# A change to a kernel

A Trainium2 kernel in raw Bass. Each change is traced through the code before it is run; then its result is given, and at the end why.

## The inputs

The reference program's inputs, by name, type and shape:

~~~text
L0_attn_x: float32 [16, 1024, 256]
L0_attn_Wq: float32 [256, 256]
L0_attn_bq: float32 [256]
L0_attn_Wk: float32 [256, 256]
L0_attn_Wv: float32 [256, 256]
L0_attn_bv: float32 [256]
L0_attn_Wo: float32 [256, 256]
L0_attn_bo: float32 [256]
L0_attn_lna_w: float32 [256]
L0_attn_lnc_w: float32 [16]
L0_attn_lnd_w: float32 [16]
L0_attn_Wlq: float32 [16, 16]
L0_attn_blq: float32 [16]
L0_attn_Wlk: float32 [16, 16]
L0_attn_blk: float32 [16]
L0_attn_Wlv: float32 [16, 16]
L0_attn_blv: float32 [16]
L0_attn_temp: float32 []
L0_attn_threshold: float32 []
L0_attn_factor: float32 []
L0_ffn_W: float32 [256, 256]
L0_ffn_b: float32 [256]
L0_ffn_lora_down: float32 [4, 100]
L0_ffn_lora_up: float32 [50, 4]
L0_ffn_down_aux: float32 [100, 256]
L0_ffn_up_aux: float32 [256, 50]
L1_attn_q_w: float32 [256, 256]
L1_attn_q_b: float32 [256]
L1_attn_kv_w: float32 [256, 512]
L1_attn_kv_b: float32 [512]
L1_attn_o_w: float32 [256, 256]
L1_attn_o_b: float32 [256]
L1_ffn_W_r: float32 [256, 256]
L1_ffn_W_k: float32 [256, 256]
L1_ffn_W_v: float32 [256, 256]
L1_ffn_mu_r: float32 [256]
L1_ffn_mu_k: float32 [256]
~~~

## The kernel

This version passes the check below. Parts that the changes do not touch are left out, as marked.

~~~python
import concourse.bass as bass
from concourse import mybir
from contextlib import ExitStack
FP32 = mybir.dt.float32
BF16 = mybir.dt.bfloat16
FP32R = mybir.dt.float32r
ALU = mybir.AluOpType
ACT = mybir.ActivationFunctionType
AX = mybir.AxisListType
P = 128
B, T, D = 16, 1024, 256
NH, HD = 16, 16
DC = D // P
E0 = 16
RT = B * E0 // P
BPT = P // E0
HPC = P // HD
MS = 512
TPM = MS // P
STEPS = B * T // MS
GH = 4
NG = NH // GH
QT = T // P
# ... lines 24 to 34 stand in the diff
    def __init__(self, eng, sem, base=0):
        self.eng, self.sem, self.base, self.n = eng, sem, base, 0
    def __call__(self, ins):
        self.n += 1
        ins.then_inc(self.sem, 1)
        self.eng.wait_ge(self.sem, self.base + self.n)
def prepare(nc, a, scr):
    ctx = ExitStack()
    with ctx:
        def sb(name, shape, dt=FP32):
            return ctx.enter_context(nc.sbuf_tensor(name, shape, dt))
        def sem(name):
            return ctx.enter_context(nc.semaphore(name))
        NC = B * DC
        W = NC * E0
        ROUNDS = 3
        ident = sb("p_ident", [P, P])
        ones = sb("p_ones", [P, P])
# ... lines 53 to 97 left out
        smax = sb("p_smax", [P, NC])
        ssum = sb("p_ssum", [P, NC])
# ... lines 100 to 105 stand in the diff
        b_raw, b_turned, b_dif, b_o = pair[1], pair[2], bank[5], bank[1]
        b_dev = b_mean
# ... lines 108 to 118 left out
        s_mean_pe, s_cen, s_sq, s_var_pe, s_ve, s_rstd, s_wide, s_dev_pe, s_nrm = (
            [sem(f"p_{w}_{n}") for n in "qk"]
# ... lines 121 to 125 left out
        s_raw_pe = sem("p_raw_pe")
        s_raw = [sem("p_raw_dve"), sem("p_raw_act")]
# ... lines 128 to 133 stand in the diff
        whole = lambda bk: bk[:, 0:RT * D].rearrange("p (r n) -> p r n", r=RT)
# ... lines 135 to 150 left out
        def _(sp):
            for b in range(B):
                at = b % BPT * E0
                if b % 2 == 0:
                    sp.dma_start(x[at:at + E0, b // BPT, :], a["x"][b, 0:E0, :]).then_inc(s_xin, 16)
            for dst, src in first_sp:
# ... lines 157 to 167 stand in the diff
            pool.memset(neghalf[:, :, :], -0.5).then_inc(s_const, 1)
# ... lines 169 to 182 left out
            for it in range(ROUNDS):
# ... lines 184 to 189 stand in the diff
            avgm = avg[:, :, :].rearrange("p h d -> p (h d)")
# ... lines 191 to 202 left out
            def variance(n, it):
                pe.wait_ge(s_sq[n], it + 1)
                for c in range(W // P):
                    mm = pe.matmul(b_var[n][:, c * HPC:(c + 1) * HPC], sq[n][:, c * P:(c + 1) * P], avgh[:, :],
                                   start=True, stop=True)
                mm.then_inc(s_var_pe[n], 1)
            def deviation(n, it):
                pe.wait_ge(s_wide[n], it + 1)
                for c in range(W // P):
                    mm = pe.transpose(b_dev[n][:, c * P:(c + 1) * P],
                                      wide[n][:, c, :, :].rearrange("p h d -> p (h d)"), ident[:, :])
                mm.then_inc(s_dev_pe[n], 1)
            def products(rows, spread):
                for c in range(NC):
                    at = 32 * (c % 4)
                    mm = pe.matmul(b_raw[at:at + 32, c // 4 * P:(c // 4 + 1) * P], rows[:, c * E0:c * E0 + 2 * E0],
                                   spread[:, c, :, :].rearrange("p h n -> p (h n)"), start=True, stop=True)
                return mm
            def turn_back(copied):
                for half in range(2):
                    pe.wait_ge(s_raw[half], copied)
                for c in range(NC // 4):
                    mm = pe.transpose(b_turned[:, c * P:(c + 1) * P], raw[:, c // 4, c % 4 * P:(c % 4 + 1) * P], ident[:, :])
# ... lines 226 to 228 left out
            for k in range(DC):
                for r in range(RT):
                    at = (k * RT + r) * P
                    mm = pe.transpose(b_x[:, at:at + P], xn[:, r, k * P:(k + 1) * P], ident[:, :])
# ... lines 233 to 236 left out
            for n in (1, 0, 2):
                for k in range(DC):
                    for c in range(DC):
                        mm = pe.matmul(b_lat[n][:, k * RT * P:(k + 1) * RT * P], wqkv[:, n, c, k * P:(k + 1) * P],
# ... lines 241 to 502 left out
def project(nc, a, scr):
    ctx = ExitStack()
    with ctx:
        def sb(name, shape, dt=FP32):
            return ctx.enter_context(nc.sbuf_tensor(name, shape, dt))
        def sem(name):
            return ctx.enter_context(nc.semaphore(name))
        ident = sb("j_ident", [P, P])
# ... lines 511 to 534 left out
        x1s = [sb(f"j_x1s{i}", [P, DC, MS], FP32R) for i in range(2)]
        mix = sb("j_mix", [P, 2, DC, MS])
# ... lines 537 to 543 stand in the diff
        ksq = [sb(f"j_ksq{i}", [P, DC, MS], FP32R) for i in range(2)]
# ... lines 545 to 547 left out
        bank = [ctx.enter_context(nc.psum_tensor(f"j_b{i}", [P, 2 * 512], FP32)) for i in range(4)]
        s_w = sem("j_weights")
        s_set = sem("j_set")
# ... lines 551 to 561 left out
        s_wh = sem("j_w_hi_done")
# ... lines 563 to 570 stand in the diff
        s_kv, s_ffn, s_xo, s_res = sem("j_kv_pe"), sem("j_ffn_ready"), sem("j_xo_ready"), sem("j_res_ready")
        s_q_out, s_k_out = sem("j_q_stored"), [sem(f"j_k_stored{i}") for i in range(2)]
# ... lines 573 to 575 left out
        s_xbias = sem("j_xbias")
# ... lines 577 to 583 stand in the diff
        every = lambda t, n=TPM: t.rearrange("p (o n) -> p o n", o=1).to_broadcast([P, n, D])
        block = ctx.enter_context(nc.Block())
        lo = [(ident[:, :], a["ident"])]
        stage = [full[:, i // DC, i % DC, :].rearrange("p (k n) -> p k n", k=DC) for i in range(4)]
        stage += [rest[:, i // DC, i % DC, :].rearrange("p (k n) -> p k n", k=DC) for i in range(3)]
        lo += [(stage[i], src.rearrange("(k p) n -> p k n", p=P)) for i, src in enumerate(
            (scr["w0"], a["q_w"], a["kv_w"][:, 0:D], a["kv_w"][:, D:2 * D], a["WrT"], a["WkkT"], a["WvvT"]))]
# ... lines 591 to 598 left out
        def _(sp):
            sp.dma_start(x[:, 0, :, :], xt[0]).then_inc(s_x[0], 16)
            for dst, src in lo[1::2]:
                sp.dma_start(dst, src).then_inc(s_w, 16)
            sp.dma_start(x[:, 1, :, :], xt[1]).then_inc(s_x[1], 16)
# ... lines 604 to 611 stand in the diff
                sp.dma_start(res_d[m], res[:, half, :, :]).then_inc(s_res_out[half], 16)
            def step(b, half, first, more):
# ... lines 614 to 624 left out
                store_parts(0, 0, b, half, m + 1, s_q_out)
            step(0, 0, True, True)
            step(0, 1, False, True)
            with sp.Fori(1, B - 1) as b:
                for half in range(2):
                    step(b, half, False, True)
# ... lines 631 to 639 stand in the diff
        def _(pe):
            def turn(bk, src):
                for k in range(DC):
                    for t in range(TPM):
                        at = k * MS + t * P
                        mm = pe.transpose(bk[:, at:at + P], src[:, t, k * P:(k + 1) * P], ident[:, :])
                return mm
            TERMS = [(k, x, y) for k in range(DC) for x, y in ((0, 0), (0, 1), (1, 0))]
            def by_token(bk, src, weight):
                for t in range(TPM):
                    for n, (k, x, y) in enumerate(TERMS):
                        mm = pe.matmul(bk[:, t * D:(t + 1) * D], src[x][:, k, t * P:(t + 1) * P], weight[y][:, k, :],
                                       start=(n == 0), stop=(n == len(TERMS) - 1))
                return mm
            def by_dim(bk, src, weight):
                for c in range(DC):
                    for n, (k, y, x) in enumerate(TERMS):
                        mm = pe.matmul(bk[:, c * MS:(c + 1) * MS], weight[y][:, k, c * P:(c + 1) * P], src[x][:, k, :],
# ... lines 658 to 697 left out
            pe.wait_ge(s_set, N_SET)
# ... lines 699 to 708 left out
            step(STEPS - 2, 0, False, True)
            step(STEPS - 1, 1, False, False)
            pe.wait_ge(s_ksl, STEPS)
            by_token(bank[3], ksq, w["wvv"]).then_inc(s_kv, 1)
        @block.scalar
# ... lines 714 to 722 stand in the diff
                    act.wait_ge(s_kk if i == 1 else s_r, m)
                nc.scalar.copy(mixs[0][:, i, :, :], mix[:, i, :, :]).then_inc(s_mixh[i], 1)
            def step(m, b, half, first, more):
                own, other = bank[2 + half], bank[3 - half]
                act.wait_ge(s_t2, m + 1)
                nc.scalar.copy(x1s[0][:, :, :], chunks(bank[0]))
                nc.scalar.copy(x1T[:, half, :, 1:MS + 1], chunks(bank[0])).then_inc(s_x1T, 1)
                if more:
                    act.wait_ge(s_t1, m + 2)
                    act.wait_ge(s_f0, m + 1)
                    nc.scalar.copy(xT[0][:, :, :], chunks(bank[1])).then_inc(s_xT, 1)
                act.wait_ge(s_x1T, m + 1)
                if half == 1:
                    nc.scalar.copy(x1T[:, 1, :, 0:1], x1T[:, 0, :, MS:MS + 1]).then_inc(s_xmu, 1)
                for i in (1, 0):
                    if not first:
                        act.wait_ge(s_mixl[i], m)
# ... lines 740 to 752 stand in the diff
                i.then_inc(s_full[0], 1)
# ... lines 754 to 773 stand in the diff
                    act.wait_ge(s_ksq, m)
# ... lines 775 to 783 left out
                nc.scalar.activation(gate[:, :, :], rows(other), ACT.Tanh, scale=0.5).then_inc(s_tanh, 1)
            for dst, src in lo[0::2]:
                act.dma_start(dst, src).then_inc(s_w, 16)
            act.wait_ge(s_w, n_w)
            flat4 = lambda t: t.rearrange("p a k n -> p (a k n)")
            nc.scalar.copy(flat4(w_hi[:, 0:4, :, :]), flat4(full[:, :, :, :])).then_inc(s_wh, 1)
            nc.scalar.copy(flat4(w_hi[:, 4:6, :, :]), flat4(rest[:, :, :, :])[:, 0:2 * DC * D]).then_inc(s_wh, 1)
            nc.scalar.activation(w_hi[:, 6, :, :].rearrange("p k n -> p (k n)"),
                                 flat4(rest[:, :, :, :])[:, 2 * DC * D:3 * DC * D], ACT.Copy, scale=0.5).then_inc(s_wh, 1)
            act.wait_ge(s_set, N_SET)
            act.wait_ge(s_t1, 1)
            nc.scalar.copy(xT[0][:, :, :], chunks(bank[1])).then_inc(s_xT, 1)
            step(0, 0, 0, True, True)
            step(1, 0, 1, False, True)
            with act.Fori(1, B - 1) as b:
                for half in range(2):
# ... lines 800 to 806 stand in the diff
            STEP_LINKS, PRO_LINKS = 4, 6
# ... lines 808 to 821 left out
            def layer0(m, half, link, first=False, meanwhile=None):
# ... lines 823 to 826 left out
                V.tensor_tensor(x1[:, half, :, :], rows(bank[2 + half]), x[:, half, :, :], ALU.add).then_inc(s_x1, 1)
# ... lines 828 to 853 left out
            def step(m, b, half, base, more, norm):
                static = isinstance(m, int)
                first = static and m == 0
# ... lines 857 to 904 left out
            V.scalar_tensor_tensor(w_lo[:, 6, :, :].rearrange("p k n -> p (k n)"),
                                   flat4(rest[:, :, :, :])[:, 2 * DC * D:3 * DC * D], 0.5,
                                   w_hi[:, 6, :, :].rearrange("p k n -> p (k n)").bitcast(FP32),
                                   ALU.mult, ALU.subtract).then_inc(s_set, 1)
            V.tensor_scalar(qbias[:, :], qbias[:, :], HD ** -0.5, None, ALU.mult).then_inc(s_set, 1)
            V.tensor_scalar(omu[:, :, :], mu[:, :, :], -1.0, 1.0, ALU.mult, ALU.add).then_inc(s_set, 1)
            V.tensor_tensor(bias0[:, 0, :], bias0[:, 0, :], bias0[:, 1, :], ALU.add).then_inc(s_set, 1)
            dve.wait_ge(s_set, N_SET)
            dve.wait_ge(s_xT, 1)
            V.tensor_tensor(xT[1][:, :, :], chunks(bank[1]), xT[0][:, :, :].bitcast(FP32),
                            ALU.subtract).then_inc(s_xTl, 1)
# ... lines 916 to 927 left out
        def _(pool):
            pool.memset(neghalf[:, :], -0.5).then_inc(s_neg, 1)
            pool.memset(v[:, :, :, :, HD:VW], 1.0).then_inc(s_set, 1)
            pool.memset(x1T[:, 0, :, 0:1], 0.0).then_inc(s_set, 1)
# ... lines 932 to 937 left out
            def with_bias(m, b, half):
                pool.wait_ge(s_xn, m + 1)
                if half == 0:
                    pool.tensor_tensor(x[:, half, :, :], x[:, half, :, :], every(bias0[:, 0, :]), ALU.add).then_inc(s_xbias, 1)
                    pool.wait_ge(s_xbias, b + 1)
                    pool.wait_ge(s_att, 16 * (b + 1))
# ... lines 944 to 975 stand in the diff
                if norm:
# ... lines 977 to 979 left out
            pool.wait_ge(s_set, N_SET)
# ... lines 981 to 986 left out
            with pool.Fori(1, B - 1) as b:
                for half in range(2):
# ... lines 989 to 995 stand in the diff
    key_side = [(j, 0, P * j, half - P * j) for j in range(QT // 2)]
    key_side += [(j, 1, max(half, P * j), T - max(half, P * j)) for j in range(QT)]
    return key_side
KEY_QUADS = quads()
NQ = len(KEY_QUADS)
def per_bank(n):
    return 512 // n if n in (128, 256) else 1
def max_units():
# ... lines 1004 to 1008 left out
    for i in range(QT):
        for k0 in range(0, (i + 1) * P, 512):
            w = min(512, (i + 1) * P - k0)
            units += (packed if w <= 256 else wide)(i, k0, w)
    return units
# ... lines 1014 to 1029 stand in the diff
    out = []
    for t in range(GROUPS):
        b, g = divmod(t, NG)
        for x, (r, h0) in enumerate(PIECES):
            out.append((t + at[x], "exp", t, x))
        for r in range(NQ):
# ... lines 1036 to 1059 left out
def attend(nc, a, scr, out):
    ctx = ExitStack()
    with ctx:
        def sb(name, shape, dt=FP32):
            return ctx.enter_context(nc.sbuf_tensor(name, shape, dt))
        def sem(name):
            return ctx.enter_context(nc.semaphore(name))
        ident = sb("t_ident", [P, P])
# ... lines 1068 to 1084 stand in the diff
        yT = sb("t_yT", [P, DC, T])
        res = sb("t_res", [P, QT, D])
        o = sb("t_o", [P, QT, D])
# ... lines 1088 to 1094 stand in the diff
        s_qk = [sem(f"t_qk_in{g}") for g in range(NG)]
        s_vin = [sem(f"t_v_in{g}") for g in range(NG)]
        s_a = sem("t_a_pe")
        s_au = sem("t_a_used")
# ... lines 1099 to 1105 left out
        s_mp = sem("t_split_step")
        s_mw = sem("t_mrows_written")
        s_m = [sem(f"t_m_in{g}") for g in range(NG)]
        s_res = sem("t_res_in")
        s_out = sem("t_out_stored")
        PLAN = plan()
        SLOT = [e for e in PLAN if e[0] in ("max", "rows", "norm", "turn", "out")]
        number = {e: n for n, e in enumerate(SLOT)}
        used = [sum(e[0] != "turn" for e in SLOT[:n + 1]) for n in range(len(SLOT))]
# ... lines 1115 to 1166 stand in the diff
                    load_k(sp, b + 1, g)
                    load_v(b + 1, g)
                if what == "residual":
                    if t > 0:
                        sp.wait_ge(s_au, used[number["out", t - 1, 1]])
                    sp.dma_start(res[:, :, :], resd[t]).then_inc(s_res, 16)
                if what == "store":
                    sp.wait_ge(s_au, used[number["out", t, 1]])
                    sp.dma_start(outd[t], o[:, :, :]).then_inc(s_out, 16)
            sp.wait_ge(s_out, 16 * B)
        @block.tensor
        def _(pe):
            def free_slot(n):
# ... lines 1180 to 1183 left out
                else:
                    pe.wait_ge(s_au, used[n - 2])
            def largest(t, u, n):
                i, k0, w, parts = MAX_UNITS[u]
                b, g = divmod(t, NG)
# ... lines 1189 to 1211 stand in the diff
                for x in range(4):
                    mm = pe.transpose(apair[n % 2][:, 0, x * P:(x + 1) * P], yu[:, c, x * P:(x + 1) * P], ident[:, :])
                mm.then_inc(s_a, 1)
            def by_channel(b, k, n):
                pe.wait_ge(s_au, used[number["norm", NG * b + NG - 1, 1]])
                free_slot(n)
                for t in range(QT):
                    mm = pe.transpose(apair[n % 2][:, t // 4, t % 4 * P:(t % 4 + 1) * P],
                                      y[:, b % 2, t, k * P:(k + 1) * P], ident[:, :])
                mm.then_inc(s_a, 1)
            def projected(b, half, n):
                pe.wait_ge(s_at, DC * (b + 1))
                free_slot(n)
                for x in range(4):
                    t = 4 * half + x
                    for k in range(DC):
                        mm = pe.matmul(apair[n % 2][:, x // 2, x % 2 * D:(x % 2 + 1) * D], yT[:, k, t * P:(t + 1) * P],
# ... lines 1229 to 1248 stand in the diff
                b, g = divmod(t, NG)
# ... lines 1250 to 1257 left out
                for h in range(GH):
                    mm = pe.matmul(ybank[32 * h:32 * h + 32, q0 - 512 * c:q0 - 512 * c + w],
                                   v[g][:, j, h * VW:h * VW + 32], prob[:, (NQ * t + r) % 3, h, 0:w],
                                   start=(j == 0), stop=(j == (QT // 2 if c == 0 else QT) - 1))
                mm.then_inc(s_pv, 1)
            pe.wait_ge(s_c0, 16 * 4)
            pe.wait_ge(s_set, 5)
# ... lines 1265 to 1278 left out
                    weigh(t, x)
# ... lines 1280 to 1292 stand in the diff
                act.wait_ge(s_pv, NQ * t + (4 if c == 0 else NQ))
                if t > 0:
                    act.wait_ge(s_a, number["norm", t - 1, c] + 1)
                nc.scalar.copy(yu[:, c, :], ybank[:, :]).then_inc(s_yu, 1)
            def turned_y(b, k):
                n = number["turn", b, k]
# ... lines 1299 to 1309 stand in the diff
                if what == "exp":
                    exponent(t, x)
                elif what == "copy":
# ... lines 1313 to 1316 left out
        def _(dve):
            V = nc.vector
            def largest(t, u, n):
                i, k0, w, parts = MAX_UNITS[u]
                z, bk = t % 2, apair[n % 2]
                if u == 0 and t > 1:
                    dve.wait_ge(s_mp, SPLITS * (t - 1))
                dve.wait_ge(s_a, n + 1)
                if i < QT // 2:
                    dst = mx[:, z, :, :, i]
# ... lines 1327 to 1336 stand in the diff
                                    mx2[:, z, 0, :, :, :].rearrange("p s x i -> p (s x) i"),
                                    mx2[:, z, 1, :, :, :].rearrange("p s x i -> p (s x) i"), ALU.min).then_inc(s_mx, 1)
            def lifted(t, n):
# ... lines 1340 to 1346 stand in the diff
                piece = apair[n % 2][:, 0, :].rearrange("p (t h n) -> p t h n", t=4, h=GH)
                V.reciprocal(rec[:, c, :, :], piece[:, :, :, HD]).then_inc(s_mx, 1)
                dve.wait_ge(s_mx, done["norm", t, c])
                V.tensor_tensor(
                    y[:, b % 2, 4 * c:4 * c + 4, g * GH * HD:(g + 1) * GH * HD].rearrange("p t (h d) -> p t h d", d=HD),
                    piece[:, :, :, 0:HD],
                    rec[:, c, :, :].rearrange("p t (h o) -> p t h o", o=1).to_broadcast([P, 4, GH, HD]),
                    ALU.mult).then_inc(s_au, 1)
            def summed(b, half, n):
                dve.wait_ge(s_a, n + 1)
                if half == 0:
                    dve.wait_ge(s_res, 16 * (b + 1))
                    if b > 0:
                        dve.wait_ge(s_out, 16 * b)
                V.tensor_tensor(o[:, 4 * half:4 * half + 4, :].rearrange("p t n -> p (t n)"),
                                apair[n % 2][:, :, :].rearrange("p x n -> p (x n)"),
                                res[:, 4 * half:4 * half + 4, :].rearrange("p t n -> p (t n)"), ALU.add).then_inc(s_au, 1)
            dve.wait_ge(s_set, 4)
            for g in range(NG):
                i = V.memset(v[g][:, :, GH * VW:VPAD], 0.0)
            i.then_inc(s_set, 1)
            for what, t, x in PLAN:
                if what == "max":
                    largest(t, x, number[what, t, x])
                elif what == "rows":
# ... lines 1372 to 1375 left out
                    summed(t, x, number[what, t, x])
# ... lines 1377 to 1391 stand in the diff
                pool.affine_select(piece, piece, [[0, GH], [1, P]], ALU.is_ge, zero, base=0,
# ... lines 1393 to 1409 stand in the diff
                elif what == "split":
                    split(t)
def kernel(**inputs):
# ... lines 1413 to 1418 left out
        array = np.ascontiguousarray(array)
# ... lines 1420 to 1428 left out
    for name, of in turned.items():
        give(name, np.asarray(inputs[of]).T)
    for name, of in plain.items():
# ... lines 1432 to 1453 left out
    k_pos = np.stack([t - t % 8, t % 8, np.full(T, 8)]).astype(bf16)
    slope = np.broadcast_to(head[:, None] / NH, (NH, T))
    q_pos = np.stack([slope, slope, -head[:, None] * (t // P)[None, :]]).astype(bf16)
# ... lines 1457 to 1460 left out
        return nc.dram_tensor(name, shape, dt, kind="Internal").ap()
    scr = {"w0": scratch("scr_w0", (D, D)), "attn0": scratch("scr_attn0", (B * E0, D)),
           "qs": scratch("scr_q", (3, B, D, T), BF16), "ks": scratch("scr_k", (3, B, D, T), BF16),
           "v": scratch("scr_v", (B, T, NH * VW)), "res": scratch("scr_res", (B, T, D)),
           "m": scratch("scr_m", (NG, 3 * GH * QT, P), BF16)}
# ... lines 1466 to 1471 left out
~~~

## The check

Each version is built for the chip and then run in the instruction-level simulator with its race detector on. The run must end, and the outputs must be finite and agree with the reference within bounds. A version can fail by a data race, a semaphore race, a deadlock, NaN or inf, wrong values, a read of memory that it has not written, or a refusal by the build. The simulator fills memory that was never written with NaN and refuses most reads of bytes that still belong to an earlier tile.

## Change 1, to the kernel above

~~~diff
--- before.py
+++ after.py
@@ -24,11 +24,6 @@
 VW = HD + 1
 VPAD = GH * VW + 32 - VW
 NPOS = 3
-NSLOT = 6
-KA = NPOS + NSLOT * HD
-KB = KA + 3
-Q_PART = [0, 0, 0, 1, 1, 2]
-K_PART = [0, 1, 2, 0, 1, 0]
 EPS = 1e-5
 BIG = -1e30
 class Chain:
@@ -100,6 +95,8 @@
         ai = [sb(f"p_ai{i}", [P, W]) for i in range(ROUNDS)]
         dif = sb("p_dif", [P, W])
         dsum = sb("p_dsum", [P, 8])
+        pos = [sb(f"p_pos{i}", [P, NPOS * n * T // P], BF16) for i, n in enumerate((NH, GH))]
+        posf = [sb(f"p_posf{i}", [P, NPOS * n * T // P]) for i, n in enumerate((NH, GH))]
         pair = [ctx.enter_context(nc.psum_tensor(f"p_b{i}", [P, 1024], FP32)) for i in range(4)]
         bank = [pair[i // 2][:, i % 2 * 512:(i % 2 + 1) * 512] for i in range(8)]
         b_lora, b_x, b_lat, b_mean, b_var = bank[0], bank[1], bank[2:5], bank[5:7], bank[0:2]
@@ -128,6 +125,10 @@
         s_dif, s_dif_pe, s_conv, s_sel = (sem(f"p_{n}") for n in ("dif_ready", "dif_pe", "conv", "sel"))
         s_o_pe, s_o, s_out = sem("p_o_pe"), sem("p_o"), sem("p_stored")
         s_link = sem("p_dve_link")
+        s_pos = sem("p_positions")
+        scr["qpos"] = nc.dram_tensor("scr_qpos", (NPOS, NH, T), FP32, kind="Internal").ap()
+        scr["kpos"] = nc.dram_tensor("scr_kpos", (NPOS, GH, T), FP32, kind="Internal").ap()
+        flat_pos = lambda t: t.rearrange("a h (o n) -> (a h o) n", n=8).rearrange("(p m) n -> p (m n)", p=P)
         groups = lambda t: t.rearrange("p (c n) -> p c n", n=E0)
         turned = b_turned[:, :].rearrange("p (c n) -> p c n", n=2 * E0)[:, :, 0:E0]
         col = lambda t: t.rearrange("p (h o) -> p h o", o=1)
@@ -157,11 +158,16 @@
                 sp.dma_start(dst, src).then_inc(s_in, 16)
             for dst, src in late:
                 sp.dma_start(dst, src).then_inc(s_late, 16)
+            for i, name in enumerate(("q_pos", "k_pos")):
+                sp.dma_start(pos[i][:, :], flat_pos(a[name])).then_inc(s_pos, 16)
+            for i, name in enumerate(("qpos", "kpos")):
+                sp.wait_ge(s_pos, 32 + i + 1)
+                sp.dma_start(flat_pos(scr[name]), posf[i][:, :]).then_inc(s_out, 16)
             sp.wait_ge(s_lora, 3)
             sp.dma_start(scr["w0"].rearrange("(k p) n -> p k n", p=P), wt[:, :, :]).then_inc(s_out, 16)
             sp.wait_ge(s_o, 1)
             sp.dma_start(scr["attn0"].rearrange("(r p) n -> p r n", p=P), xn[:, :, :]).then_inc(s_out, 16)
-            sp.wait_ge(s_out, 32)
+            sp.wait_ge(s_out, 64)
         @block.gpsimd
         def _(pool):
             pool.memset(ones[:, :], 1.0).then_inc(s_const, 1)
@@ -184,6 +190,9 @@
                 power(0, it)
                 if it + 1 < ROUNDS:
                     power(1, it + 1)
+            pool.wait_ge(s_pos, 32)
+            for i in range(2):
+                pool.tensor_copy(posf[i][:, :], pos[i][:, :]).then_inc(s_pos, 1)
         @block.tensor
         def _(pe):
             bdm = bd[:, :, :, :].rearrange("p n h d -> p n (h d)")
@@ -537,7 +546,7 @@
         mixs = [sb(f"j_mixs{i}", [P, 2, DC, MS], FP32R) for i in range(2)]
         full = sb("j_full", [P, 2, DC, MS])
         rest = sb("j_rest", [P, 2, DC, MS])
-        part = sb("j_part", [P, 3, 3, DC, MS], BF16)
+        part = sb("j_part", [P, 3, 2, DC, MS], FP32R)
         v = sb("j_v", [P, 2, TPM, NH, VW])
         kact = sb("j_kact", [P, DC, MS])
         kfull = sb("j_kfull", [P, DC, MS])
@@ -563,8 +572,7 @@
         s_neg = sem("j_neghalf_set")
         s_q, s_full = sem("j_q_pe"), [sem("j_q_full"), sem("j_k_full")]
         s_k = sem("j_k_pe")
-        s_hi, s_res1 = [sem("j_q_hi"), sem("j_k_hi")], [sem("j_q_res1"), sem("j_k_res1")]
-        s_mid, s_lo = [sem("j_q_mid"), sem("j_k_mid")], [sem("j_q_lo"), sem("j_k_lo")]
+        s_hi, s_lo = [sem("j_q_hi"), sem("j_k_hi")], [sem("j_q_lo"), sem("j_k_lo")]
         s_v, s_vb = sem("j_v_pe"), sem("j_v_ready")
         s_kk, s_relu, s_ksq = sem("j_kk_pe"), sem("j_relu"), sem("j_ksq")
         s_r, s_tanh = sem("j_r_pe"), sem("j_tanh")
@@ -577,7 +585,9 @@
         xt = a["x"].rearrange("b (h t p) c -> (b h) p t c", p=P, t=TPM)
         res_d = scr["res"].rearrange("b (h t p) c -> (b h) p t c", p=P, t=TPM)
         v_d = scr["v"].rearrange("b (h t p) c -> (b h) p t c", p=P, t=TPM)
-        part_d = [scr[n].rearrange("s b (k p) t -> b s p k t", p=P) for n in ("qs", "ks")]
+        for n in ("qf", "kf"):
+            scr[n] = nc.dram_tensor("scr_" + n, (2, B, D, T), FP32, kind="Internal").ap()
+        part_d = [scr[n].rearrange("s b (k p) t -> b s p k t", p=P) for n in ("qf", "kf")]
         att_d = scr["attn0"].rearrange("(b t) n -> b t n", t=E0)
         rows = lambda bk: bk[:, :].rearrange("p (t n) -> p t n", t=TPM)
         chunks = lambda bk: bk[:, :].rearrange("p (k n) -> p k n", k=DC)
@@ -604,8 +614,9 @@
             sp.dma_start(att[:, :], att_d[0]).then_inc(s_att, 16)
             def store_parts(n, slot, b, half, done, s_out):
                 sp.wait_ge(s_lo[n], done)
-                for s in range(3):
-                    sp.dma_start(part_d[n][b, s][:, :, half * MS:(half + 1) * MS], part[:, slot, s, :, :]).then_inc(s_out, 16)
+                for s in range(2):
+                    sp.dma_start(part_d[n][b, s][:, :, half * MS:(half + 1) * MS],
+                                 part[:, slot, s, :, :].bitcast(FP32)).then_inc(s_out, 16)
             def store_late(m, b, half):
                 store_parts(1, 1 + half, b, half, m + 1, s_k_out[half])
                 sp.wait_ge(s_res, m + 1)
@@ -631,9 +642,9 @@
             for half in range(2):
                 step(B - 1, half, False, False)
             store_late(STEPS - 1, B - 1, 1)
-            sp.wait_ge(s_q_out, 48 * STEPS)
+            sp.wait_ge(s_q_out, 32 * STEPS)
             for n in range(2):
-                sp.wait_ge(s_k_out[n], 48 * B)
+                sp.wait_ge(s_k_out[n], 32 * B)
                 sp.wait_ge(s_v_out[n], 16 * B)
                 sp.wait_ge(s_res_out[n], 16 * B)
         @block.tensor
@@ -714,9 +725,6 @@
         def _(act):
             def high_part(n, slot):
                 nc.scalar.copy(part[:, slot, 0, :, :], full[:, n, :, :]).then_inc(s_hi[n], 1)
-            def middle_part(n, slot, m):
-                act.wait_ge(s_res1[n], m + 1)
-                nc.scalar.copy(part[:, slot, 1, :, :], rest[:, n, :, :]).then_inc(s_mid[n], 1)
             def mix_high(i, m, first):
                 act.wait_ge(s_mix[i], m + 1)
                 if not first:
@@ -740,13 +748,10 @@
                     for k in range(DC):
                         nc.scalar.activation(mix[:, i, k, :], x1T[:, half, k, 1:MS + 1], ACT.Copy,
                                              scale=mu[:, i, k:k + 1]).then_inc(s_xmu, 1)
-                if not first:
-                    middle_part(1, 2 - half, m - 1)
                 mix_high(1, m, first)
                 act.wait_ge(s_q, m + 1)
                 if not first:
-                    act.wait_ge(s_res1[0], m)
-                    act.wait_ge(s_hi[0], m)
+                    act.wait_ge(s_lo[0], m)
                 for k in range(DC):
                     i = nc.scalar.activation(full[:, 0, k, :], own[:, k * MS:(k + 1) * MS], ACT.Identity,
                                              bias=qbias[:, k:k + 1], scale=HD ** -0.5)
@@ -754,20 +759,18 @@
                 mix_high(0, m, first)
                 act.wait_ge(s_full[0], m + 1)
                 if not first:
-                    act.wait_ge(s_q_out, 48 * m)
+                    act.wait_ge(s_q_out, 32 * m)
                 high_part(0, 0)
                 act.wait_ge(s_k, m + 1)
                 if not first:
-                    act.wait_ge(s_res1[1], m)
-                    act.wait_ge(s_hi[1], m)
+                    act.wait_ge(s_lo[1], m)
                 for k in range(DC):
                     i = nc.scalar.activation(full[:, 1, k, :], bank[0][:, k * MS:(k + 1) * MS], ACT.Identity,
                                              bias=kbias[:, k:k + 1])
                 i.then_inc(s_full[1], 1)
-                middle_part(0, 0, m)
                 act.wait_ge(s_full[1], m + 1)
                 if not (isinstance(b, int) and b == 0):
-                    act.wait_ge(s_k_out[half], 48 * b)
+                    act.wait_ge(s_k_out[half], 32 * b)
                 high_part(1, 1 + half)
                 act.wait_ge(s_kk, m + 1)
                 if not first:
@@ -800,7 +803,6 @@
                     step(2 * b + half, b, half, False, True)
             step(STEPS - 2, B - 1, 0, False, True)
             step(STEPS - 1, B - 1, 1, False, False)
-            middle_part(1, 2, STEPS - 1)
         @block.vector
         def _(dve):
             V = nc.vector
@@ -944,32 +946,23 @@
                     pool.tensor_tensor(x[0:E0, half, 0, :], x[0:E0, half, 0, :], att[:, :], ALU.add).then_inc(s_xb, 1)
                 else:
                     pool.tensor_tensor(x[:, half, :, :], x[:, half, :, :], every(bias0[:, 0, :]), ALU.add).then_inc(s_xb, 1)
-            def remainder(n, slot, m):
+            def low_part(n, slot, m):
                 pool.wait_ge(s_hi[n], m + 1)
-                pool.tensor_tensor(rest[:, n, :, :], full[:, n, :, :], part[:, slot, 0, :, :],
-                                   ALU.subtract).then_inc(s_res1[n], 1)
-            def low_part(n, slot, m):
-                pool.wait_ge(s_mid[n], m + 1)
-                pool.tensor_tensor(part[:, slot, 2, :, :], rest[:, n, :, :], part[:, slot, 1, :, :],
+                pool.tensor_tensor(part[:, slot, 1, :, :], full[:, n, :, :], part[:, slot, 0, :, :].bitcast(FP32),
                                    ALU.subtract).then_inc(s_lo[n], 1)
             def add_ffn(m, half):
                 pool.wait_ge(s_xo, m + 1)
                 pool.wait_ge(s_ffn, m + 1)
                 pool.tensor_tensor(res[:, half, :, :], res[:, half, :, :], ffn[:, :, :], ALU.add).then_inc(s_res, 1)
             def step(m, b, half, first, more, norm):
-                remainder(0, 0, m)
                 if more:
                     rs1(m + 1)
-                if not first:
-                    low_part(1, 2 - half, m - 1)
+                low_part(0, 0, m)
                 if not first:
                     add_ffn(m - 1, 1 - half)
                 if norm:
                     rs0(m + 2)
-                low_part(0, 0, m)
-                if not first:
-                    pool.wait_ge(s_lo[1], m)
-                remainder(1, 1 + half, m)
+                low_part(1, 1 + half, m)
                 if not (isinstance(b, int) and b == 0):
                     pool.wait_ge(s_res_out[half], 16 * b)
                 pool.tensor_tensor(res[:, half, :, :], x1[:, half, :, :], every(obias[:, :]), ALU.add).then_inc(s_xo, 1)
@@ -989,7 +982,6 @@
                     step(2 * b + half, b, half, False, True, True)
             step(STEPS - 2, B - 1, 0, False, True, False)
             step(STEPS - 1, B - 1, 1, False, False, False)
-            low_part(1, 2, STEPS - 1)
             add_ffn(STEPS - 1, 1)
 def quads():
     half = T // 2
@@ -1014,16 +1006,24 @@
 MAX_UNITS = max_units()
 NU = len(MAX_UNITS)
 GROUPS = NG * B
-PIECES = [(r, h0) for r in range(NQ) for h0 in range(0, GH, per_bank(KEY_QUADS[r][3]))]
+PIECES = []
+for _r, _q in enumerate(KEY_QUADS):
+    PIECES += [(_r, [h]) for h in range(GH)] if _q[3] > 256 else [(_r, [x, x + 2]) for x in range(2)]
 NP_ = len(PIECES)
 FIRST_PIECE = [min(x for x, p in enumerate(PIECES) if p[0] == r) for r in range(NQ)] + [NP_]
 DIAGONAL = [r for r, (j, c, q0, w) in enumerate(KEY_QUADS) if q0 == j * P]
 LEAD = 1.5
 SUB = 16
 NSUB = P // SUB - 1
+HALF = P // 2
+TERMS = ((0, 0), (0, 1), (1, 0))
+KD = len(TERMS) * HD
+KA = KD + NPOS
+KB = KA + 2
 KM = KB + NSUB
+LARGE = -2.0 ** 100
 def plan():
-    columns = [per_bank(KEY_QUADS[r][3]) * KEY_QUADS[r][3] for r, h0 in PIECES]
+    columns = [len(hs) * KEY_QUADS[r][3] for r, hs in PIECES]
     at = [sum(columns[:x]) / sum(columns) for x in range(NP_ + 1)]
     load = [len(u[3]) * u[2] + 130 for u in MAX_UNITS]
     when = [sum(load[:u]) / sum(load) for u in range(NU)]
@@ -1068,17 +1068,17 @@
         identb = sb("t_identb", [P, P], BF16)
         amask = sb("t_amask", [P, P], BF16)
         blocks = sb("t_blocks", [NSUB, P])
-        blockb = sb("t_blockb", [NSUB, P], BF16)
+        before = sb("t_before", [NSUB, P])
+        ones = sb("t_ones", [2, T])
         ow = sb("t_ow", [P, DC, D])
-        q_op = [sb(f"t_q{g}", [P, GH, T], BF16) for g in range(NG)]
-        k_op = [sb(f"t_k{g}", [P, GH, T], BF16) for g in range(NG)]
+        q_op = [sb(f"t_q{g}", [P, GH // 2, T], FP32R) for g in range(NG)]
+        k_op = [sb(f"t_k{g}", [P, GH // 2, T], FP32R) for g in range(NG)]
         v = [sb(f"t_v{g}", [P, QT, VPAD], FP32) for g in range(NG)]
         prob = sb("t_prob", [P, 3, GH, 512])
         mx = sb("t_mx", [P, 2, 2, 2, QT])
         mx2 = sb("t_mx2", [P, 2, 2, 2, 2, QT // 2])
-        mrest = sb("t_mrest", [P, 2, GH * QT])
-        mpart = sb("t_mpart", [P, 3, GH * QT], BF16)
-        mrows = sb("t_mrows", [3 * GH * QT, P], BF16)
+        mpart = sb("t_mpart", [P, 2, 2, 2 * QT], FP32R)
+        mrows = sb("t_mrows", [2 * GH * QT, P])
         yu = sb("t_yu", [P, 2, 512])
         rec = sb("t_rec", [P, 2, 4, GH])
         y = sb("t_y", [P, 2, QT, D])
@@ -1088,7 +1088,6 @@
         apair = [ctx.enter_context(nc.psum_tensor(f"t_a{i}", [P, 2, 512], FP32)) for i in range(2)]
         bbank = [ctx.enter_context(nc.psum_tensor(f"t_b{i}", [P, 512], FP32)) for i in range(3)]
         ybank = ctx.enter_context(nc.psum_tensor("t_y0", [P, 512], FP32))
-        abf = [t[:, 0, :].bitcast(BF16) for t in apair]
         s_c0 = sem("t_const_in")
         s_c = [sem(f"t_const_in{g}") for g in range(NG)]
         s_set = sem("t_set")
@@ -1115,52 +1114,54 @@
         turned = [sum(e[0] == "turn" for e in SLOT[:n + 1]) for n in range(len(SLOT))]
         small = [e for e in SLOT if e[0] == "norm" or (e[0] == "max" and e[2] == NU - 1)]
         done = {e: n + 1 for n, e in enumerate(small)}
-        LOADS = 2 * NSLOT
-        SPLITS = 4
-        qs = scr["qs"].rearrange("s b (h d) t -> s b d h t", d=HD)
-        ks = scr["ks"].rearrange("s b (h d) t -> s b d h t", d=HD)
+        LOADS = 4 * len(TERMS)
+        SPLITS = 2
+        qs = scr["qf"].rearrange("a b (g s x d) t -> a b g x d s t", g=NG, s=2, x=2)
+        ks = scr["kf"].rearrange("a b (g s x d) t -> a b g x d s t", g=NG, s=2, x=2)
+        qp = scr["qpos"].rearrange("a (g s x) t -> g x a s t", g=NG, x=2)
+        kp = scr["kpos"].rearrange("a (s x) t -> x a s t", x=2)
+        m_d = nc.dram_tensor("scr_m2", (NG, 2, 2 * 2 * QT, P), FP32, kind="Internal").ap()
+        rows = lambda t, x, lo, hi: t[HALF * x + lo:HALF * x + hi, :, :].bitcast(FP32)
         vs = scr["v"].rearrange("b (j p) (g c) -> b g p j c", p=P, g=NG)
         resd = scr["res"].rearrange("b (t p) c -> b p t c", p=P)
         outd = out.rearrange("b (t p) c -> b p t c", p=P)
         def load_q(eng, b, g):
-            for s in range(NSLOT):
-                at = NPOS + s * HD
-                eng.dma_start(q_op[g][at:at + HD, :, :],
-                              qs[Q_PART[s], b][:, g * GH:(g + 1) * GH, :]).then_inc(s_qk[g], 16)
+            for x in range(2):
+                for n, (part, _) in enumerate(TERMS):
+                    eng.dma_start(rows(q_op[g], x, HD * n, HD * n + HD), qs[part, b, g, x]).then_inc(s_qk[g], 16)
         def load_k(eng, b, g):
-            for s in range(NSLOT):
-                at = NPOS + s * HD
-                eng.dma_start(k_op[g][at:at + HD, :, :],
-                              ks[K_PART[s], b][:, g * GH:(g + 1) * GH, :]).then_inc(s_qk[g], 16)
+            for x in range(2):
+                for n, (_, part) in enumerate(TERMS):
+                    eng.dma_start(rows(k_op[g], x, HD * n, HD * n + HD), ks[part, b, g, x]).then_inc(s_qk[g], 16)
         def exps(t, r):
             return NP_ * t + FIRST_PIECE[r + 1]
-        tiles = lambda t: t.rearrange("p (o n) -> p o n", o=1).to_broadcast([NSUB, GH * QT, P])
+        tiles = lambda t: t.rearrange("p (o n) -> p o n", o=1).to_broadcast([NSUB, 2 * QT, P])
         block = ctx.enter_context(nc.Block())
         @block.sync
         def _(sp):
             def load_v(b, g):
                 sp.dma_start(v[g][:, :, 0:GH * VW], vs[b, g]).then_inc(s_vin[g], 16)
             for g in range(NG):
-                sp.dma_start(q_op[g][0:NPOS, :, :], a["q_pos"][:, g * GH:(g + 1) * GH, :]).then_inc(s_c[g], 16)
                 load_q(sp, 0, g)
                 if g == 0:
                     sp.dma_start(identb[:, :], a["identb"]).then_inc(s_c0, 16)
+                    sp.wait_ge(s_set, 4)
+                for x in range(2):
+                    sp.dma_start(rows(q_op[g], x, KB, KM).rearrange("p s (i n) -> p (s i) n", n=P),
+                                 tiles(before[:, :])).then_inc(s_c[g], 16)
+                for x in range(2):
+                    sp.dma_start(rows(q_op[g], x, KD, KA), qp[g, x]).then_inc(s_c[g], 16)
             for g in range(NG):
-                sp.dma_start(q_op[g][KB:KM, :, :].rearrange("p h (i n) -> p (h i) n", n=P),
-                             tiles(a["bmask"][SUB:P:SUB, :])).then_inc(s_c[g], 16)
                 load_v(0, g)
-            sp.wait_ge(s_set, 5)
-            for g in range(NG):
-                sp.dma_start(k_op[g][KB:KM, :, :].rearrange("p h (i n) -> p (h i) n", n=P),
-                             tiles(blockb[:, :])).then_inc(s_c[g], 16)
             for what, t, x in PLAN:
                 b, g = divmod(t, NG)
                 if what == "lift":
                     sp.wait_ge(s_au, used[number["rows", t, 0]])
-                    sp.dma_start(scr["m"][g], mrows[:, :]).then_inc(s_mw, 16)
+                    sp.dma_start(m_d[g].rearrange("x r q -> (x r) q"), mrows[:, :]).then_inc(s_mw, 16)
                     sp.wait_ge(s_mw, 16 * (t + 1))
-                    sp.dma_start(q_op[g][KA:KB, :, :].rearrange("p h t -> p (h t)"),
-                                 scr["m"][g].rearrange("(s n) q -> s (n q)", s=3)).then_inc(s_m[g], 16)
+                    for y in range(2):
+                        sp.dma_start(rows(q_op[g], y, KA, KB).rearrange("a s t -> a (s t)"),
+                                     m_d[g, y].rearrange("(a n) q -> a (n q)", a=2)).then_inc(s_m[g], 16)
                 if what == "load" and b + 1 < B:
                     sp.wait_ge(s_pv, NQ * (t + 1))
                     load_q(sp, b + 1, g)
@@ -1189,23 +1190,27 @@
                 bk = apair[n % 2]
                 if u == 0:
                     if b == 0:
-                        pe.wait_ge(s_c[g], 16 * 5)
+                        pe.wait_ge(s_c[g], 16 * 10)
                     pe.wait_ge(s_qk[g], 16 * LOADS * (b + 1))
                 free_slot(n)
                 diagonal = k0 + w == (i + 1) * P
                 for two in range(0, len(parts), 2):
                     for h, x, at in parts[two:two + 2]:
-                        mm = pe.matmul(bk[:, x, at:at + w], q_op[g][0:KA, h, i * P:(i + 1) * P],
-                                       k_op[g][0:KA, h, k0:k0 + w], start=True, stop=not diagonal)
+                        mm = pe.matmul(bk[:, x, at:at + w], q_op[g][HALF * x:HALF * x + KA, h // 2, i * P:(i + 1) * P],
+                                       k_op[g][HALF * x:HALF * x + KA, h // 2, k0:k0 + w], start=True, stop=not diagonal)
                     if diagonal:
-                        for h, x, at in parts[two:two + 2]:
-                            mm = pe.matmul(bk[:, x, at + w - P:at + w], identb[:, :], amask[:, :], start=False, stop=True)
+                        for swap in range(2):
+                            for h, x, at in parts[two:two + 2]:
+                                lo = HALF * (x ^ swap)
+                                mm = pe.matmul(bk[:, x, at + w - P:at + w], identb[lo:lo + HALF, :], amask[lo:lo + HALF, :],
+                                               start=False, stop=swap == 1)
                 mm.then_inc(s_a, 1)
             def transposed_max(t, n):
                 pe.wait_ge(s_mp, SPLITS * (t + 1))
                 free_slot(n)
-                pe.transpose(abf[n % 2][0:3 * GH * QT, 0:P], mpart[:, :, :].rearrange("p s n -> p (s n)"),
-                             identb[:, :]).then_inc(s_a, 1)
+                pe.transpose(apair[n % 2][0:2 * GH * QT, 0, 0:P],
+                             mpart[:, :, :, :].rearrange("p x a n -> p (x a n)").bitcast(FP32),
+                             ident[:, :]).then_inc(s_a, 1)
             def by_query(t, c, n):
                 pe.wait_ge(s_yu, 2 * t + c + 1)
                 free_slot(n)
@@ -1229,20 +1234,22 @@
                                        ow[:, k, :], start=(k == 0), stop=(k == DC - 1))
                 mm.then_inc(s_a, 1)
             def logits(t, x):
-                r, h0 = PIECES[x]
+                r, heads = PIECES[x]
                 j, c, q0, w = KEY_QUADS[r]
                 b, g = divmod(t, NG)
                 p = NP_ * t + x
                 if x == 0:
-                    pe.wait_ge(s_m[g], 16 * (b + 1))
+                    pe.wait_ge(s_m[g], 32 * (b + 1))
                 if p >= 3:
                     pe.wait_ge(s_e, p - 2)
                 first = P if r in DIAGONAL else 0
-                for s in range(per_bank(w)):
-                    for n, lo, hi in ((KM, 0, first), (KB, first, w)):
+                for n, h in enumerate(heads):
+                    at = HALF * (h % 2)
+                    for deep, lo, hi in ((KM, 0, first), (KB, first, w)):
                         if lo < hi:
-                            mm = pe.matmul(bbank[p % 3][:, s * w + lo:s * w + hi], k_op[g][0:n, h0 + s, j * P:(j + 1) * P],
-                                           q_op[g][0:n, h0 + s, q0 + lo:q0 + hi], start=True, stop=True)
+                            mm = pe.matmul(bbank[p % 3][:, n * w + lo:n * w + hi],
+                                           k_op[g][at:at + deep, h // 2, j * P:(j + 1) * P],
+                                           q_op[g][at:at + deep, h // 2, q0 + lo:q0 + hi], start=True, stop=True)
                 mm.then_inc(s_b, 1)
             def weigh(t, r):
                 j, c, q0, w = KEY_QUADS[r]
@@ -1280,13 +1287,13 @@
         @block.scalar
         def _(act):
             def exponent(t, x):
-                r, h0 = PIECES[x]
-                w = KEY_QUADS[r][3]
-                p, q, m = NP_ * t + x, NQ * t + r, per_bank(w)
+                r, heads = PIECES[x]
+                w, m = KEY_QUADS[r][3], len(heads)
+                p, q = NP_ * t + x, NQ * t + r
                 if x == FIRST_PIECE[r] and q >= 3:
                     act.wait_ge(s_pv, q - 2)
                 act.wait_ge(s_b, p + 1)
-                nc.scalar.activation(prob[:, q % 3, h0:h0 + m, 0:w],
+                nc.scalar.activation(prob[:, q % 3, heads[0]:heads[-1] + 1:2, 0:w],
                                      bbank[p % 3][:, 0:m * w].rearrange("p (h n) -> p h n", h=m),
                                      ACT.Exp).then_inc(s_e, 1)
             def copy_y(t, c):
@@ -1299,11 +1306,16 @@
                 act.wait_ge(s_a, n + 1)
                 nc.scalar.copy(yT[:, k, :].rearrange("p (x n) -> p x n", x=2), apair[n % 2][:, :, :]).then_inc(s_at, 1)
             for g in range(NG):
-                act.dma_start(k_op[g][0:NPOS, :, :], a["k_pos"]).then_inc(s_c[g], 16)
                 load_k(act, 0, g)
                 if g == 0:
                     act.dma_start(amask[:, :], a["amask"]).then_inc(s_c0, 16)
-                act.dma_start(k_op[g][KA:KB, :, :], a["k_one"]).then_inc(s_c[g], 16)
+                    act.wait_ge(s_set, 4)
+                for x in range(2):
+                    act.dma_start(rows(k_op[g], x, KD, KA), kp[x]).then_inc(s_c[g], 16)
+                    act.dma_start(rows(k_op[g], x, KA, KB),
+                                  ones[:, :].rearrange("p (o n) -> p o n", o=1).to_broadcast([2, 2, T])).then_inc(s_c[g], 16)
+                    act.dma_start(rows(k_op[g], x, KB, KM).rearrange("p s (i n) -> p (s i) n", n=P),
+                                  tiles(blocks[:, :])).then_inc(s_c[g], 16)
             act.dma_start(ident[:, :], a["ident"]).then_inc(s_c0, 16)
             act.dma_start(ow[:, :, :], a["o_w"].rearrange("(k p) n -> p k n", p=P)).then_inc(s_c0, 16)
             for what, t, x in PLAN:
@@ -1327,10 +1339,10 @@
                 else:
                     dst = mx2[:, z, k0 // 512, :, :, i - QT // 2]
                 if len(parts) == GH:
-                    V.tensor_reduce(dst.rearrange("p s x -> p x s"), bk[:, :, 0:2 * w].rearrange("p x (s n) -> p x s n", s=2),
+                    V.tensor_reduce(dst, bk[:, :, 0:2 * w].rearrange("p x (s n) -> p x s n", s=2),
                                     AX.X, ALU.max, negate=True).then_inc(s_au, 1)
                 else:
-                    V.tensor_reduce(dst[:, parts[0][0] // 2, :], bk[:, :, 0:w], AX.X, ALU.max, negate=True).then_inc(s_au, 1)
+                    V.tensor_reduce(dst[:, :, parts[0][0] // 2], bk[:, :, 0:w], AX.X, ALU.max, negate=True).then_inc(s_au, 1)
                 if u == NU - 1:
                     dve.wait_ge(s_au, used[n])
                     V.tensor_tensor(mx[:, z, :, :, QT // 2:QT].rearrange("p s x i -> p (s x) i"),
@@ -1340,7 +1352,7 @@
                 dve.wait_ge(s_a, n + 1)
                 if t > 0:
                     dve.wait_ge(s_mw, 16 * t)
-                V.tensor_copy(mrows[:, :], abf[n % 2][0:3 * GH * QT, 0:P]).then_inc(s_au, 1)
+                V.tensor_copy(mrows[:, :], apair[n % 2][0:2 * GH * QT, 0, 0:P]).then_inc(s_au, 1)
             def normal(t, c, n):
                 b, g = divmod(t, NG)
                 dve.wait_ge(s_a, n + 1)
@@ -1377,15 +1389,17 @@
         @block.gpsimd
         def _(pool):
             zero = pool.to_reg(0.0)
-            pool.memset(blocks[:, :], 1.0).then_inc(s_set, 1)
+            pool.memset(blocks[:, :], 1.0)
+            pool.memset(before[:, :], LARGE)
+            pool.memset(ones[:, :], 1.0).then_inc(s_set, 1)
             pool.wait_ge(s_set, 1)
             pool.affine_select(blocks[:, :], blocks[:, :], [[1, P]], ALU.is_ge, zero, base=-SUB,
                                channel_multiplier=-SUB).then_inc(s_set, 1)
-            pool.wait_ge(s_set, 2)
+            pool.affine_select(before[:, :], before[:, :], [[-1, P]], ALU.is_ge, zero, base=SUB - 1,
+                               channel_multiplier=SUB).then_inc(s_set, 1)
+            pool.wait_ge(s_set, 3)
             pool.affine_select(blocks[:, :], blocks[:, :], [[-1, P]], ALU.is_ge, zero, base=2 * SUB - 1,
                                channel_multiplier=SUB).then_inc(s_set, 1)
-            pool.wait_ge(s_set, 3)
-            pool.tensor_copy(blockb[:, :], blocks[:, :]).then_inc(s_set, 1)
             def mask(t, r):
                 pool.wait_ge(s_e, exps(t, r))
                 piece = prob[:, (NQ * t + r) % 3, :, 0:P]
@@ -1393,17 +1407,13 @@
                                    channel_multiplier=-1).then_inc(s_mask, 1)
             def split(t):
                 n = SPLITS * t
-                flat = mx[:, t % 2, :, :, :].rearrange("p s x i -> p (s x i)")
+                flat = mx[:, t % 2, :, :, :].rearrange("p x s i -> p x (s i)")
                 pool.wait_ge(s_mx, done["max", t, NU - 1])
                 if t > 0:
                     pool.wait_ge(s_a, number["rows", t - 1, 0] + 1)
-                pool.tensor_copy(mpart[:, 0, :], flat).then_inc(s_mp, 1)
+                pool.tensor_copy(mpart[:, :, 0, :], flat).then_inc(s_mp, 1)
                 pool.wait_ge(s_mp, n + 1)
-                pool.tensor_tensor(mrest[:, 0, :], flat, mpart[:, 0, :], ALU.subtract).then_inc(s_mp, 1)
-                pool.wait_ge(s_mp, n + 2)
-                pool.tensor_copy(mpart[:, 1, :], mrest[:, 0, :]).then_inc(s_mp, 1)
-                pool.wait_ge(s_mp, n + 3)
-                pool.tensor_tensor(mpart[:, 2, :], mrest[:, 0, :], mpart[:, 1, :], ALU.subtract).then_inc(s_mp, 1)
+                pool.tensor_tensor(mpart[:, :, 1, :], flat, mpart[:, :, 0, :].bitcast(FP32), ALU.subtract).then_inc(s_mp, 1)
             for what, t, x in PLAN:
                 if what == "mask":
                     mask(t, x)
~~~

### Trace

1. The diff, hunk by hunk.
 - Constants: `NSLOT`, `Q_PART`, `K_PART` go. Later `KD = 48`, `KA = 51`, `KB = 53`, `KM = 60`, `HALF = 64`.
 - prepare: `pos`, `posf`, `s_pos`, DRAM `qpos`/`kpos`; two loads, two Pool casts, two stores; final `s_out` 32 to 64.
 - project: `part` becomes `[P, 3, 2, DC, MS]` FP32R; `s_res1`, `s_mid` go; DRAM `qf`/`kf`; store counts 48 to 32; `middle_part` and `remainder` go; Pool order changes.
 - attend tables: `PIECES` as head lists, `plan` columns.
 - attend buffers: `q_op`/`k_op` `[P, 2, T]` FP32R, `before`, `ones`, `mpart`, `mrows`; `abf` goes.
 - attend loads: `s_c` 5 to 10, `LOADS = 12`, `m_d`, two lift loads.
 - attend PE: 64-row operands, split mask matmuls, fp32 transpose.
 - attend ACT, DVE, Pool: stepped `prob` write, `mx` as (x, s), new set-up, `SPLITS = 2`.

2. prepare, shapes. `q_pos` is 3·16·1024; `flat_pos` gives 6144 rows of 8, then 128 by 48·8 = 384, which equals `NPOS*16*T//P`. `k_pos` gives 12·8 = 96. Both match `pos` and `posf`. The Pool copy from BF16 to FP32 is in SBUF, so it is legal there, and the DMAs cast nothing.

3. prepare, order. The two loads bring `s_pos` to 32; Pool waits 32, so both have landed; its copies give 33 and 34, and SP waits 33, then 34. Can a DMA meet the wait for 33? No: no DMA increment remains after 32. Four stores end at 64, matching `sp.wait_ge(s_out, 64)`. SP now waits on Pool before storing `w0`, but every printed SP input load precedes that wait, and the later SP instructions shown are stores. No cycle closes.

4. project, buffers. `part` grows from 18432 to 24576 bytes per partition; the other tiles are partly left out, so the total cannot be formed. ACT writes `part[:, slot, 0]`, Pool writes `part[:, slot, 1]` from `full` and the bitcast high part. The store waits `s_lo[n]`, which Pool raises only after `s_hi[n]`, so both halves are written. Two stores of 16 give 32 per step; 32·STEPS for q and 32·B per k slot match the final waits.

5. project, reuse. At m = 1, ACT overwrites `full[:, 0]` after `s_lo[0] >= 1`, after the Pool read of step 0; that value also implies ACT's own `high_part` finished. `part` slot 0 is rewritten after `s_q_out >= 32`, both stores of step 0. At b = 1, slot `1 + half` waits `s_k_out[half] >= 32`. At m = 31 the same holds with `s_lo >= 31` and `s_q_out >= 992`. `rest` has no more loop writers, so the dropped `pool.wait_ge(s_lo[1], m)` protects nothing.

6. project, deadlock. Pool step m now runs `rs1(m + 1)`, `low_part(0)`, `add_ffn(m - 1)`, `rs0(m + 2)`, `low_part(1)`. Can `rs1(m + 1)` need `low_part(0, m)`? The only printed waiters on `s_lo` are SP's stores and ACT in step m + 1. The old order also placed `rs1(m + 1)` before `low_part(0, m)`. ACT at step m needs `s_lo[0] >= m`, which comes behind `rs1(m)`; the normalised input ACT handles at step m already depends on that. `low_part(1, m - 1)` sits where `remainder(1, m - 1)` sat. The last step produces both low parts itself, so the removed tail calls leave no debt.

7. attend, loads. `load_q` issues 2·3 DMAs and `load_k` 6: 12, equal to `LOADS`. Source `qs[part, b, g, x]` is `[16, 2, 1024]`, equal to its destination rows. Terms fill rows 0–47, positions 48–50, maxima or ones 51–52, block rows 53–59; the second half adds 64 and ends below 124. `s_c[g]` receives 2 + 2 from SP and 6 from ACT, which is 10. Every row up to `KM` has a writer. FP32 views sit on both sides of each DMA, so no cast is requested; the Trainium skill puts casts, a float32r destination among them, on GpSimd, and the bitcast avoids that.

8. attend, set-up. Pool writes `blocks`, `before`, `ones`, with one increment on the last. The skill's warning is that a Pool core may pass another; each core's own partitions stay in order, and the selects use the same partitions. The increment reaches 1 before either select. The values 2, 3, 4 follow in Pool order, and SP and ACT both wait 4. DVE then makes 5, which PE waits for. `before[p, n]` is −2^100 for n < 16(p + 1), and `blocks[p, n]` is 1 for 16(p + 1) ≤ n < 16(p + 2): a query before a key's block gets −2^100 and exponent zero.

9. attend, head layout. The reduction view `p x (s n)` and `parts[..][0] // 2` fix h = 2s + x. `q_op` row half x with index `h // 2` agrees, as does the DRAM split `(g s x d)`. `mx` is now (x, s, i), and both reductions write it in that order.

10. attend, row tiles. The skill warns that different row tiles must not write one PSUM bank at once. The first pair writes tile 0 to bank 0 and tile 1 to bank 1. With `swap = 0` the same pairing repeats. With `swap = 1`, tile 1 writes bank 0. Can it overlap tile 0's write to bank 0? It must follow tile 1's write to bank 1, issued after tile 0's equal-length bank 0 write, and the skill has matmuls start and complete in program order. The next pair reverses through the same staggering. This is close but ordered by the printed sequence; the two 64-row products add to the whole mask. `start=True` of the second pair clears bits only after the first pair's accumulation is issued in full.

11. attend, logits. A piece holds `[h]`, or `[x, x + 2]` with w ≤ 256: one row tile per bank, at most 512 columns. Bank reuse waits `s_e >= p - 2`. ACT writes `heads[0]:heads[-1] + 1:2`: for `[1, 3]` this is 1:4:2, two heads; for `[h]`, one. `exps` counts through `FIRST_PIECE[r + 1]`, so Pool masks after every head.

12. attend, maxima. `mpart` flattens to 64 columns; transpose output is 64 by 128 and `mrows` matches. Row x·32 + a·16 + s·8 + i maps through `m_d[g, y]` to `[2, 2048]`, the row view of `q_op`. Two loads give `s_m` 32(b + 1), as PE waits. `split` raises `s_mp` by 2, matching `SPLITS` in PE and DVE. For t = 4 the earlier `load` wait on `s_pv` covers old reads of rows 51–52, and PE's earlier `s_m` wait covers the old `m_d` reads.

13. attend space and precision. `q_op` and `k_op` keep their bytes (8192 per tile); net growth is about 4.4 KB, mostly `ones`, and the large printed tiles stay well under 208 KiB. Three FP32R products drop only low times low, the scheme `TERMS` already uses in project; positions and block values are exact powers or BF16 values.

14. Forecast. No printed count, shape or order fails. The riskiest new access is the crossed mask matmul into a bank another row tile wrote; `for swap in range(2)` with its alternating parts closes it. Remaining doubt lies in the unsummed project space and in a builder rule on FP32R operands filled by DMA through a bitcast, on which the Trainium skill does not say. A pass is expected.

Verdict before the run: it passes the check (chance of passing: 69 in 100).

### Result

The version failed with a data race.

~~~text
PsumBankConflict: PSUM bank conflict (core 0): PE WRITE(t_a0) and the earlier PE WRITE(t_a0) both use PSUM bank 0, partitions 0-31, and nothing orders them: the earlier instruction is PE instruction #5067 and engine PE is only synchronized with PE instructions through #5064. PSUM collision: two Tensor Engine matmuls from different row tiles (stationary operands at SBUF partitions 0 and 64, tiling mode 64x128) write the same PSUM bank quadrant (partitions 0-127 and 0-127) without ordering. The PE array runs different row tiles of one tiling mode concurrently; on trn2 this is NRT error 1004 (PSUM_COLLISION) at 4 or more fp32 columns per matmul and silently wrong sums at 1-2 columns.
Prior Instruction I-4244 :  PE Matmult out=[dt.float32@t_a0_set:[[1024, 128], [1, 128]]] in=[dt.bfloat16@t_amask_set:[[128, 64], [1, 128]], dt.bfloat16@t_identb_set:[[128, 64], [1, 128]]] start_tensor_calc=False stop_tensor_calc=False tile_size=(64, 128) tile_position=(0, 0) 
Current Instruction I-4246 :  PE Matmult out=[dt.float32@t_a0_set:[[1024, 128], [1, 128]]] in=[dt.bfloat16@t_amask_set+8192:[[128, 64], [1, 128]], dt.bfloat16@t_identb_set+8192:[[128, 64], [1, 128]]] start_tensor_calc=False stop_tensor_calc=True tile_size=(64, 128) tile_position=(64, 0) 
~~~

## Trying a fix

The message names two unordered PE writes of `t_a0` bank 0. I-4244 has operands at partition 0, `tile_position=(0, 0)`; I-4246 has them at offset 8192, `tile_position=(64, 0)`. Between them stands the `swap = 0` matmul for bank 1. The line `lo = HALF * (x ^ swap)` sets this off: bank `x` takes row tile `x`, then the other one. Step 10 rests on program order and equal lengths, but row tiles of one mode run concurrently, and queue order does not separate their writes. A repair can supply both 64-row halves of the mask product from row tile `x`. Half-swapped copies of `identb` and `amask` do that and keep the 64-row tiling. In `logits`, a bank changes row tile only behind the `s_e` wait, so nothing there needs mending.

~~~diff
--- before.py
+++ after.py
@@ -1068,4 +1068,6 @@
         identb = sb("t_identb", [P, P], BF16)
         amask = sb("t_amask", [P, P], BF16)
+        identw = sb("t_identw", [P, P], BF16)
+        amaskw = sb("t_amaskw", [P, P], BF16)
         blocks = sb("t_blocks", [NSUB, P])
         before = sb("t_before", [NSUB, P])
@@ -1146,4 +1148,7 @@
                 if g == 0:
                     sp.dma_start(identb[:, :], a["identb"]).then_inc(s_c0, 16)
+                    for x in range(2):
+                        sp.dma_start(identw[HALF * x:HALF * x + HALF, :],
+                                     a["identb"][HALF - HALF * x:P - HALF * x, :]).then_inc(s_c0, 16)
                     sp.wait_ge(s_set, 4)
                 for x in range(2):
@@ -1200,8 +1205,8 @@
                                        k_op[g][HALF * x:HALF * x + KA, h // 2, k0:k0 + w], start=True, stop=not diagonal)
                     if diagonal:
-                        for swap in range(2):
+                        for swap, (unit, low) in enumerate(((identb, amask), (identw, amaskw))):
                             for h, x, at in parts[two:two + 2]:
-                                lo = HALF * (x ^ swap)
-                                mm = pe.matmul(bk[:, x, at + w - P:at + w], identb[lo:lo + HALF, :], amask[lo:lo + HALF, :],
+                                lo = HALF * x
+                                mm = pe.matmul(bk[:, x, at + w - P:at + w], unit[lo:lo + HALF, :], low[lo:lo + HALF, :],
                                                start=False, stop=swap == 1)
                 mm.then_inc(s_a, 1)
@@ -1268,5 +1273,5 @@
                                    start=(j == 0), stop=(j == (QT // 2 if c == 0 else QT) - 1))
                 mm.then_inc(s_pv, 1)
-            pe.wait_ge(s_c0, 16 * 4)
+            pe.wait_ge(s_c0, 16 * 8)
             pe.wait_ge(s_set, 5)
             for what, t, x in PLAN:
@@ -1310,4 +1315,7 @@
                 if g == 0:
                     act.dma_start(amask[:, :], a["amask"]).then_inc(s_c0, 16)
+                    for x in range(2):
+                        act.dma_start(amaskw[HALF * x:HALF * x + HALF, :],
+                                      a["amask"][HALF - HALF * x:P - HALF * x, :]).then_inc(s_c0, 16)
                     act.wait_ge(s_set, 4)
                 for x in range(2):
~~~

Each bank of a slot now sees one row tile, and slot reuse stays behind `free_slot`. The swapped copies pair identity row p with mask row p, so the two products still add to the whole mask. Four more loads make eight increments of 16 on `s_c0`, matching `16 * 8`. The copies take 512 bytes per partition. What can still fail is a fault behind this first message: precision, the partly printed space, or another unordered access later in `attend`. Chance of passing: 77 in 100.

The patched version passed the check.

The pass confirms that the pairing by row tile satisfies the conflict check and that the mask values stay right; the patched version was not run on a chip. Part of `free_slot` is left out: of its body only the branch that waits `pe.wait_ge(s_au, used[n - 2])` is printed, so that slot reuse is ordered in every case rests on the pass. The patch cures the fault: each 64-row tile adds both mask products to its own bank, without a new wait between matmuls. It keeps the split and the overlap of the two tiles. It gives up 512 bytes per partition, and PE first waits for four more loads.

## Why change 1 failed

The rule that decides the case is in the message and in the Trainium skill's PSUM page: two row tiles of one tiling mode must not write one bank quadrant unless software orders them. Before the change, `identb[:, :]` and `amask[:, :]` entered at full depth and the operands of `largest` began at row 0, so no second row tile existed.

A chip is exposed: the PSUM page gives error 1004 for such writes at 4 or more columns, and here there are 128. This exact spacing of matmuls was not run there.

The trace in hindsight. Step 10 found the pair and cited the warning, then closed it with "It must follow tile 1's write to bank 1, issued after tile 0's equal-length bank 0 write". Starts and completions in program order do not mean that one matmul has ended before the next but one begins. The Trainium skill's TensorE page shows matmuls of different row tiles overlapping, with starts about 4 ns apart, so equal length gives no end before start. The absence of a semaphore wait between `swap = 0` and `swap = 1` would have shown the fault.

"The next pair reverses through the same staggering" fails for the same reason: its tile 0 logits enter bank 0 two matmuls after the tile at row 64 wrote there. The patched version removes that crossing too, because a bank keeps its row tile across pairs. Step 14 repeats the error. The counts in steps 7 and 12 hold.

To carry over. When a change splits TensorE operands over row tiles, list for each PSUM bank the tile position of each write: two row positions of one tiling mode in one bank quadrant need a wait or an explicit drain between them, and an intervening matmul to another bank is neither.
